# A change to a kernel

A Trainium2 kernel in raw Bass. Each change is traced through the code before it is run; then its result is given, and at the end why.

## The inputs

The reference program's inputs, by name, type and shape:

~~~text
L0_attn_X: float32 [32, 256, 128]
L0_attn_Wq: float32 [128, 64]
L0_attn_Wk: float32 [128, 64]
L0_attn_Wv: float32 [128, 128]
L0_ffn_classifier_weight: float32 [40, 128]
L0_ffn_e_score_correction_bias: float32 [40]
L0_ffn_gate_up_proj: float32 [40, 128, 128]
L0_ffn_down_proj: float32 [32, 128, 64]
L1_attn_xk: float32 [4, 128, 128]
L1_attn_xv: float32 [4, 128, 128]
L1_attn_time_decay: float32 [128, 1]
L1_attn_time_first: float32 [128, 1]
L1_attn_time_mix_k: float32 [1, 1, 128]
L1_attn_time_mix_v: float32 [1, 1, 128]
L1_attn_time_mix_r: float32 [1, 1, 128]
L1_attn_Wk: float32 [128, 128]
L1_attn_Wv: float32 [128, 128]
L1_attn_Wr: float32 [128, 128]
L1_attn_Wo: float32 [128, 128]
L1_ffn_q_w: float32 [128, 128]
L1_ffn_k_w: float32 [128, 128]
L1_ffn_v_w: float32 [128, 128]
L1_ffn_out_w: float32 [128, 128]
L1_ffn_gate_w: float32 [128, 128]
L1_ffn_gate_b: float32 [128]
L1_ffn_scale_w: float32 [16, 8]
L1_ffn_n1_g: float32 [128]
L1_ffn_n1_b: float32 [128]
L1_ffn_n2_g: float32 [128]
L1_ffn_n2_b: float32 [128]
L1_ffn_moe_gate_w: float32 [128, 8]
L1_ffn_moe_gate_b: float32 [8]
L1_ffn_w1: float32 [8, 128, 256]
L1_ffn_b1: float32 [8, 256]
L1_ffn_ln_g: float32 [8, 256]
L1_ffn_ln_b: float32 [8, 256]
L1_ffn_w2: float32 [8, 256, 128]
L1_ffn_b2: float32 [8, 128]
L1_ffn_res_scale: float32 [8]
~~~

## The kernel

This version passes the check below. Parts that the changes do not touch are left out, as marked.

~~~python
from contextlib import ExitStack, contextmanager
import concourse.bass as bass
from concourse import mybir
F32 = mybir.dt.float32
F32R = mybir.dt.float32r
BF16 = mybir.dt.bfloat16
I32 = mybir.dt.int32
U32 = mybir.dt.uint32
ALU = mybir.AluOpType
ACT = mybir.ActivationFunctionType
AX = mybir.AxisListType
P = 128
D = 128
EPS = 1e-5
BIG = 3e38
RSQRT_SEED = 1597463007.0
TOKEN_ROW = D + 4
RESULT_ROW = D + 2
def after(eng, sem, count):
    if isinstance(count, int) and count <= 0:
        return
    eng.wait_ge(sem, count)
@contextmanager
def semaphores(nc, phase, names):
    sems = [nc.alloc_semaphore(f"{k}_{phase}") for k in names]
    yield dict(zip(names, sems))
    nc.clear_and_free_semaphores(sems)
    nc.all_engine_barrier()
class Chain:
    def __init__(self, eng, sem, per, turn=None):
        self.eng, self.sem, self.per, self.turn = eng, sem, per, turn
    def begin(self, round_):
        self.base, self.n = round_ * self.per, 0
    def step(self, ins, between=None):
        self.n += 1
        ins.then_inc(self.sem, 1)
        if between is not None:
            next(between, None)
        self.eng.wait_ge(self.sem, self.base + self.n)
    def step_apart(self, ins):
        self.step(ins)
        self.eng.sem_inc(self.turn, 1)
    def end(self):
        assert self.n == self.per, (self.n, self.per)
PEELED = 3
def slots(eng, n, body, ahead=1):
    turns = max(0, (n - ahead - PEELED) // 2)
    looped = range(PEELED, PEELED + 2 * turns)
    more = (True,) * (ahead - 1)
    for t in range(-ahead, n + 1):
        if t not in looped:
            body(t, t % 2, t > 0, 0 <= t < n, *(0 <= t + k < n for k in range(1, ahead + 1)))
        elif t == PEELED:
            with eng.Fori(0, turns) as i:
                body(2 * i + PEELED, PEELED % 2, True, True, True, *more)
                body(2 * i + PEELED + 1, 1 - PEELED % 2, True, True, True, *more)
RSQRT_STEPS = 11
def rsqrt(v, step, y, a, t):
    step(v.tensor_scalar(t.bitcast(I32), a.bitcast(I32), 1, None, ALU.logical_shift_right))
    step(v.tensor_scalar(y.bitcast(I32), t.bitcast(I32), -1.0, RSQRT_SEED, ALU.mult, ALU.add))
    for _ in range(3):
        step(v.scalar_tensor_tensor(t, y, -0.5, y, ALU.mult, ALU.mult))
        step(v.tensor_tensor(t, t, a, ALU.mult))
        step(v.scalar_tensor_tensor(y, t, 1.5, y, ALU.add, ALU.mult))
def moments(v, step, n, st, mean, var, t):
    v.tensor_tensor(mean, st[1], st[4], ALU.add)
    v.tensor_tensor(t, st[1], st[4], ALU.subtract)
    step(v.tensor_tensor(var, st[2], st[5], ALU.add))
    v.scalar_tensor_tensor(t, t, 0.25, t, ALU.mult, ALU.mult)
    v.tensor_scalar(mean, mean, 0.5, None, ALU.mult)
    step(v.tensor_scalar(var, var, 1.0 / n, EPS, ALU.mult, ALU.add))
    step(v.tensor_tensor(var, var, t, ALU.add))
MOMENT_STEPS = 3
def both_moments(v, step, st, mean, var, t, parts):
    v.tensor_tensor(mean, st[1], st[4], ALU.add)
    v.tensor_tensor(t, st[1], st[4], ALU.subtract)
    step(v.tensor_tensor(var, st[2], st[5], ALU.add))
    v.scalar_tensor_tensor(t, t, 0.25, t, ALU.mult, ALU.mult)
    v.tensor_scalar(mean, mean, 0.5, None, ALU.mult)
    for n, f in parts:
        m = v.tensor_scalar(var[:, f], var[:, f], 1.0 / n, EPS, ALU.mult, ALU.add)
    step(m)
    step(v.tensor_tensor(var, var, t, ALU.add))
class Core:
    def __init__(self, nc, ctx, tiles):
        def sb(name, shape, dt=F32):
            return ctx.enter_context(nc.sbuf_tensor(name, shape, dt))
        self.nc, self.tiles = nc, tiles
        self.X = sb("X", [P, tiles, D])
        self.stats = sb("stats", [P, tiles, 6])
        self.mean = sb("mean", [P, tiles, 1])
        self.rstd = sb("rstd", [P, tiles, 1])
        self.ident = sb("ident", [P, P])
        self.identb = sb("identb", [P, P], BF16)
def norm_phase(nc, K, name):
    with ExitStack() as c:
        var = c.enter_context(nc.sbuf_tensor(f"var_{name}", [P, K.tiles, 1], F32))
        t = c.enter_context(nc.sbuf_tensor(f"t_{name}", [P, K.tiles, 1], F32))
# ... lines 99 to 101 left out
        def _(v):
            ch = Chain(v, s["norm_chain"], MOMENT_STEPS + RSQRT_STEPS)
            ch.begin(0)
            st = [K.stats[:, :, i:i + 1] for i in range(6)]
            moments(v, ch.step, D, st, K.mean[:], var[:], t[:])
            rsqrt(v, ch.step, K.rstd[:], var[:], t[:])
            ch.end()
class FfnWeights:
    def __init__(self, nc, K, c, cls_w, down):
        ET, H = cls_w.shape
        ER, _, I = down.shape
        pairs = ER // 2
        sb = lambda nm, s, dt=F32: c.enter_context(nc.sbuf_tensor(nm, s, dt))
        K.ER, K.ET, K.I, K.pairs = ER, ET, I, pairs
        K.wg = [sb(f"wg{k}", [P, ER, I], F32R) for k in "hl"]
        K.wu = [sb(f"wu{k}", [P, ER, I], F32R) for k in "hl"]
        K.wd = sb("wd", [P, pairs, D])
        K.wc = sb("wc", [P, ET])
        K.bias = sb("cls_bias", [P, ET])
def prologue(nc, K, T, W):
    x_dram = T["L0_attn_X"]
    cls_w, cls_b, gate_up, down = (T[f"L0_ffn_{k}"] for k in ("classifier_weight", "e_score_correction_bias", "gate_up_proj", "down_proj"))
    ER, ET, I, pairs, H = K.ER, K.ET, K.I, K.pairs, D
    E, F = W.E, W.F
    T0 = K.tiles * P
    with ExitStack() as c:
        sb = lambda nm, s, dt=F32: c.enter_context(nc.sbuf_tensor(nm, s, dt))
# ... lines 129 to 133 left out
        ps = [c.enter_context(nc.psum_tensor(f"ps_w{i}", [P, 4, P], F32)) for i in range(2)]
# ... lines 135 to 142 left out
        MOE_LOADS = 16 * (1 + 5 + 5)
# ... lines 144 to 203 left out
        def places(k, j):
            if j < ER // 4:
                return ((K.wg[k][:, 4 * j:4 * j + 4, :], ps[j % 2][:, :, 0:I]),
                        (K.wu[k][:, 4 * j:4 * j + 4, :], ps[j % 2][:, :, I:2 * I]))
            p = 4 * (j - ER // 4)
            return ((K.wd[:, p:p + 4, :], ps[j % 2][:]),)
# ... lines 210 to 254 left out
def l0_ffn(nc, K, name):
    ER, ET, pairs = K.ER, K.ET, K.pairs
    G = 4
    N = G * P
    n = K.tiles // G
    TOPK, SCALE = 6, 2.5
    HB, LAG = 4, 2
    WIDE = 4
    TURN_W = 12
    PAD = 8 - TOPK
    with ExitStack() as c:
        sb = lambda nm, s, dt=F32: c.enter_context(nc.sbuf_tensor(f"{nm}_{name}", s, dt))
        ps = lambda nm, s, dt=F32: c.enter_context(nc.psum_tensor(f"{nm}_{name}", s, dt))
# ... lines 268 to 272 left out
        wrow = [nc.dram_tensor(f"wrow{i}_{name}", (ER, N), F32).ap() for i in range(2)]
# ... lines 274 to 308 left out
        def _(pool):
            def body(t, par, prev, cur, nxt):
                for p in range(pairs):
                    if nxt and p == 3:
                        pool.wait_ge(s["xT_ready"], t + 2)
                        pool.tensor_tensor(xTl[1 - par][:], xT[1 - par][:], xTh[1 - par][:].bitcast(F32),
                                           ALU.subtract).then_inc(s["xTl_ready"], 1)
            slots(pool, n, body)
        @block.tensor
        def _(pe):
            def product(to, w, x, start=True, stop=True):
                pe.matmul(to, w[0], x[0][:], start=start, stop=False)
                pe.matmul(to, w[0], x[1][:], start=False, stop=False)
                return pe.matmul(to, w[1], x[0][:], start=False, stop=stop)
# ... lines 323 to 365 left out
            def down(t, p):
                k = t * pairs + p
                pe.wait_ge(s["hid_done"], k + 1)
                pe.matmul(po[:], K.wd[:, p, :], hid[p % HB][:], start=(p == 0), stop=(p == pairs - 1)).then_inc(s["down_done"], 1)
# ... lines 370 to 396 left out
        def _(v):
# ... lines 398 to 401 left out
            def gate(t, p):
                k = t * pairs + p
                v.wait_ge(s["silu_done"], k + 1)
                v.wait_ge(s["up_done"], k + 1)
                v.tensor_tensor(gated[p % 2][:], silu[p % 2][:], pu[p % 2][:], ALU.mult).then_inc(s["gated_done"], 1)
            def weigh(t, p):
                k = t * pairs + p
                v.wait_ge(s["gated_done"], k + 1)
                v.wait_ge(s[f"wide_loaded{p % WIDE}"], 32 * (t * (pairs // WIDE) + p // WIDE + 1))
                after(v, s["down_done"], k - HB + 1)
                v.tensor_tensor(hid[p % HB][:], gated[p % 2][:], wide[p % WIDE][:], ALU.mult).then_inc(s["hid_done"], 1)
            def zero_experts(t, par):
                v.wait_ge(s["zero_ready"], t + 1)
                after(v, s["out_read"], t)
                for j in range(G):
                    m = v.tensor_scalar(y[:, j, :], xn[par][:, j, :], zero_w[par][:, j:j + 1], None, ALU.mult)
                m.then_inc(s["y_ready"], 1)
            def finish(t):
                out.begin(t)
                v.wait_ge(s["out_turned"], t + 1)
                v.wait_ge(s["y_ready"], t + 1)
                v.tensor_tensor(ysum[:], y[:], pm[:].rearrange("p (g d) -> p g d", g=G), ALU.add).then_inc(s["out_read"], 1)
                v.wait_ge(s["out_read"], t + 1)
            def write(t):
                out.step_apart(v.scalar_tensor_tensor(K.X[:, bass.ds(t * G, G), :], ysum[:], 0.5 * SCALE,
                                                      K.X[:, bass.ds(t * G, G), :], ALU.mult, ALU.add))
            def new_stats(t):
                for j in range(G):
                    m = v.bn_stats(K.stats[:, t * G + j, :], K.X[:, t * G + j, :])
                out.step(m)
                out.end()
            def norm(t, par):
                for j in range(G):
                    m = v.tensor_scalar(xn[par][:, j, :], K.X[:, t * G + j, :], K.mean[:, t * G + j, :],
                                        K.rstd[:, t * G + j, :], ALU.subtract, ALU.mult)
                m.then_inc(s["xn_ready"], 1)
            def center(t):
                route.begin(t)
                pl = pm[:, 0:G * ET].rearrange("p (g e) -> p g e", g=G)
                v.wait_ge(s["logits_done"], t + 1)
                route.step(v.tensor_reduce(rmax[:], pl, AX.X, ALU.max))
                v.tensor_tensor(logit[:], pl, rmax[:, :, None].to_broadcast([P, G, ET]),
                                ALU.subtract).then_inc(s["logits_read"], 1)
            def softmax(t):
                v.wait_ge(s["exp_done"], t + 1)
                route.step(v.tensor_reduce(rsum[:], expd[:], AX.X, ALU.add))
                route.step(v.reciprocal(rinv[:], rsum[:]))
                route.step(v.tensor_tensor(score[:], expd[:], rinv[:, :, None].to_broadcast([P, G, ET]), ALU.mult))
                route.step_apart(v.tensor_tensor(biased[:, :, 0:ET], score[:],
                                                 K.bias[:, None, :].to_broadcast([P, G, ET]), ALU.add))
            def topk(t):
                for j in range(G):
                    m = v.max(top8[:, j, :], biased[:, j, :])
                route.step_apart(m)
            def strike(t):
                for j in range(G):
                    m = v.match_replace(struck[:, j, :], top8[:, j, :], biased[:, j, :], -BIG)
                route.step(m)
                v.scalar_tensor_tensor(w[:], struck[:, :, 0:ET], -BIG / 2, score[:], ALU.is_le, ALU.mult).then_inc(s["w_ready"], 1)
            def zero_weight(t, par):
                v.wait_ge(s["w_ready"], t + 1)
                v.sem_inc(s["turn"], 1)
                v.tensor_reduce(zero_w[par][:], w[:, :, ER:ET], AX.X, ALU.add).then_inc(s["zero_ready"], 1)
                route.end()
# ... lines 466 to 494 left out
def l0_attention(nc, K, wq_d, wk_d, wv_d, seq, name):
    DQ = wq_d.shape[1]
    R = seq // P
    assert R == 2
    n = K.tiles // R
    W = P * (R * (R + 1) // 2)
    with ExitStack() as c:
        sb = lambda nm, s, dt=F32: c.enter_context(nc.sbuf_tensor(f"{nm}_{name}", s, dt))
        ps = lambda nm, s, dt=F32: c.enter_context(nc.psum_tensor(f"{nm}_{name}", s, dt))
# ... lines 504 to 518 left out
        def _(sp):
            sp.dma_start(wq[:], wq_d).then_inc(s["w_loaded"], 16)
            sp.dma_start(wk[:], wk_d).then_inc(s["w_loaded"], 16)
            sp.dma_start(wv[:], wv_d).then_inc(s["w_loaded"], 16)
        @block.gpsimd
        def _(pool):
            pool.memset(mask[:], 0.0).then_inc(s["mask_zero"], 1)
            pool.wait_ge(s["mask_zero"], 1)
            for col in (0, 2 * P):
                m = pool.affine_select(out=mask[:, col:col + P], in_=mask[:, col:col + P], compare_op=ALU.is_ge,
                                       fill=-BIG, base=0, pattern=[[-1, P]], channel_multiplier=1)
            m.then_inc(s["mask_set"], 1)
# ... lines 531 to 596 left out
        def _(v):
# ... lines 598 to 600 left out
            def body(t, par, prev, cur, nxt, pre):
# ... lines 602 to 615 left out
                if prev:
# ... lines 617 to 621 left out
                    for j in range(R):
                        i = (t - 1) * R + j
                        m = v.scalar_tensor_tensor(K.X[:, i, :], pO[:, j, :], rinv[:, j:j + 1], K.X[:, i, :], ALU.mult, ALU.add)
                    m.then_inc(s["x_written"], 1)
                    v.wait_ge(s["x_written"], t)
                    v.sem_inc(s["turn"], 1)
                    for j in range(R):
# ... lines 629 to 634 left out
def rwkv(nc, K, T, seq, name):
    R = seq // P
    n = K.tiles // R
    CLAMP, KEPS = 60.0, 1e-8
    with ExitStack() as c:
        sb = lambda nm, s, dt=F32: c.enter_context(nc.sbuf_tensor(f"{nm}_{name}", s, dt))
        ps = lambda nm, s, dt=F32: c.enter_context(nc.psum_tensor(f"{nm}_{name}", s, dt))
# ... lines 642 to 662 left out
        def _(sp):
            for i, w in enumerate(("Wk", "Wv", "Wr", "Wo")):
                sp.dma_start(raw[:, i, :], T[f"L1_attn_{w}"]).then_inc(s["loaded"], 16)
            for i, w in enumerate(("k", "v", "r")):
                sp.dma_start(mix[:, i:i + 1], T[f"L1_attn_time_mix_{w}"].rearrange("a b c -> c (a b)")).then_inc(s["loaded"], 16)
            sp.dma_start(tdec[:], T["L1_attn_time_decay"]).then_inc(s["loaded"], 16)
            sp.dma_start(first[:], T["L1_attn_time_first"]).then_inc(s["loaded"], 16)
        LOADS = 16 * 9
# ... lines 671 to 734 left out
        def _(v):
            v.memset(keps[:], KEPS).then_inc(s["shift_set"], 1)
            v.scalar_tensor_tensor(nmean[:], K.mean[:], -1.0, K.rstd[:], ALU.mult, ALU.mult).then_inc(s["shift_set"], 1)
            for i in range(2):
                v.memset(xs[i][:, 0:1], 0.0)
# ... lines 740 to 752 left out
            def body(t, par, prev, cur, nxt, pre):
# ... lines 754 to 776 left out
                if prev:
                    v.wait_ge(s["out_done"], t)
                    v.tensor_tensor(K.X[:, bass.ds((t - 1) * R, R), :], pO[:], K.X[:, bass.ds((t - 1) * R, R), :],
                                    ALU.add).then_inc(s["x_written"], 1)
                    v.wait_ge(s["x_written"], t)
                    v.sem_inc(s["turn"], 1)
                    for j in range(R):
                        v.bn_stats(K.stats[:, (t - 1) * R + j, :], K.X[:, (t - 1) * R + j, :])
            slots(v, n, body, ahead=2)
HEADS_A_GROUP = 4
ROWS = P // HEADS_A_GROUP
def l1_ffn(nc, K, T, W, seq, name):
    with ExitStack() as c:
        Y = c.enter_context(nc.sbuf_tensor(f"Y_{name}", [P, K.tiles, TOKEN_ROW], F32))
        l1_attention(nc, K, Y, T, seq, name + "a")
        norm_phase(nc, K, name + "n")
        l1_experts(nc, K, Y, T, W, name + "e")
def l1_attention(nc, K, Y, T, seq, name):
    H, HD = T["L1_ffn_scale_w"].shape
    R = seq // P
    assert R == 2 and H * HD == D and 3 * HD < ROWS
    n = K.tiles // R
    HG = HEADS_A_GROUP
    NG = H // HG
    HH = H // 2
    USED = 3 * HD
    LAST = P - 1
    WEIGH_SLOTS = (6, 11, 14)
    PB = 8
    SM = float(HD) ** -0.5
    QC, KC, ZC, VC = 0, D, 2 * D, 2 * D + H
    WIDTH = 3 * D + H
    BAND_DMAS, ROW_DMAS = 16 * HG, 16
    with ExitStack() as c:
        sb = lambda nm, s, dt=F32: c.enter_context(nc.sbuf_tensor(f"{nm}_{name}", s, dt))
        ps = lambda nm, s, dt=F32: c.enter_context(nc.psum_tensor(f"{nm}_{name}", s, dt))
# ... lines 813 to 840 left out
        LOADS = 16 * 7
# ... lines 842 to 850 left out
            def bands(t, half):
                sp.wait_ge(s["qT_ready"], 2 * t + half + 1)
                after(sp, s["scores_done"], H * (t - 2) + HH * (half + 1) if t >= 2 else 0)
                f = slice(2 * half, 2 * half + 2)
                for i in range(HG):
                    band = slice(ROWS * i, ROWS * i + USED)
                    sp.dma_start(qD[t % 2][band, f, i, :].bitcast(F32), qT[half][band, :, :].bitcast(F32)).then_inc(s[f"qD_loaded{half}"], 16)
# ... lines 858 to 872 left out
            def max_rows(t, par, half):
                pool.wait_ge(s["mrow_ready"], 2 * t + half + 1)
                pool.sem_inc(s["pturn"], 1)
                f = slice(2 * half, 2 * half + 2)
                pool.dma_start(qD[par][LAST:P, f, :, :].rearrange("p g i q -> p (g i) q").bitcast(F32),
                               mrow[half][:].bitcast(F32)).then_inc(s[f"max_loaded{half}"], 16)
# ... lines 879 to 896 left out
            def scores(t, par, u):
                g, pair, kt, k = u // HG, u // 2 % 2, u % 2, t * H + u
                if u == 0:
                    pe.wait_ge(s["max_loaded0"], ROW_DMAS * (t + 1))
                if u == HH:
                    pe.wait_ge(s["max_loaded1"], ROW_DMAS * (t + 1))
                after(pe, s["exp_done"], k - 1)
                pe.matmul(p2[u % 2][:], kT[par][:, g, kt * P:(kt + 1) * P], qD[par][:, g, 2 * pair:2 * pair + 2, :],
                          start=True, stop=True).then_inc(s["scores_done"], 1)
            def form_max(t, par, h):
                g, i, half = h // HG, h % HG, h // HH
                if h % HH == 0:
                    pe.wait_ge(s[f"qD_loaded{half}"], BAND_DMAS * (t + 1))
                    pe.wait_ge(s["kT_ready"], 2 * t + half + 1)
                after(pe, s["nmax_done"], t * H + h - 1)
                for r in range(R):
                    m = pe.matmul(p1[h % 2][:, r, :], qD[par][0:LAST, g, i, r * P:(r + 1) * P], kT[par][0:LAST, g, :],
                                  start=True, stop=True)
                m.then_inc(s["smax_done"], 1)
            def turn_rows(half):
                for r in range(R):
                    for g in range(2):
                        f = slice((2 * half + g) * HG, (2 * half + g + 1) * HG)
                        o = slice(g * seq + r * P, g * seq + (r + 1) * P)
                        pe.transpose(pA[:, 0, o], krow[:, r, f, :], K.ident[:])
                        m = pe.transpose(pA[:, 1, o], qrow[:, r, f, :], K.ident[:])
                m.then_inc(s["kq_turned"], 1)
            def turn_max(t, half):
                pe.wait_ge(s["nmax_done"], H * t + HH * (half + 1))
                for r in range(R):
                    m = pe.transpose(pC[0:HH, r * P:(r + 1) * P], nmax[:, r, HH * half:HH * (half + 1)], K.ident[:])
                m.then_inc(s["nmax_turned"], 1)
# ... lines 929 to 942 left out
            def turn_av(t, half):
                pe.wait_ge(s["av_ready"], 2 * t + half + 1)
                for r in range(R):
                    for g in range(2):
                        o = (r * 2 + g) * P
                        m = pe.transpose(pC[:, o:o + P], av[half][:, g, r * P:(r + 1) * P], K.ident[:])
                m.then_inc(s["av_turned"], 1)
# ... lines 950 to 1028 left out
        def _(act):
# ... lines 1030 to 1032 left out
            def twice(tile, step):
                v = tile[:].rearrange("p r h (k w) -> p (r h) k w", w=HD)
                return (v[:, :, 0:2, :] if step == 1 else v[:, :, 0:3:2, :]).bitcast(F32R)
            def body(t, par, prev, cur, nxt, pre):
                for b in range(H):
# ... lines 1038 to 1084 left out
                    if b == 12 and cur:
                        act.wait_ge(s["av_done"], H * t + HH)
                        after(act, s["av_turned"], 2 * t - 1 if prev else 0)
                        act.copy(av[0][:], pav[:]).then_inc(s["av_ready"], 1)
            slots(act, n, body, ahead=2)
        @block.vector
        def _(v):
            setup = Chain(v, s["set_chain"], 1)
            setup.begin(0)
            v.memset(qD[1][:].bitcast(F32), 0.0).then_inc(s["rows_zeroed"], 1)
            v.memset(mrow[0][:].bitcast(F32), 0.0).then_inc(s["rows_zeroed"], 1)
# ... lines 1096 to 1100 left out
            v.wait_ge(s["rows_zeroed"], 3)
            setup.end()
            def low(to, x, high):
                return v.tensor_tensor(to, x, high, ALU.subtract)
            def maxima(t, h):
                v.wait_ge(s["smax_done"], t * H + h + 1)
                if h % HH == 0:
                    after(v, s["nmax_turned"], 2 * (t - 1) + h // HH + 1)
                v.tensor_reduce(nmax[:, :, h], p1[h % 2][:], AX.X, ALU.max, negate=True).then_inc(s["nmax_done"], 1)
            def queries_turned(t, half):
                v.wait_ge(s["kq_turned"], 2 * t + half + 1)
                after(v, s[f"qD_loaded{half}"], BAND_DMAS * t)
                v.tensor_copy(qT[half][:].rearrange("p g q -> p (g q)"), pA[:, 1, :]).then_inc(s["qT_ready"], 1)
            def normalise(t, half):
                pv = pC[:].rearrange("p (r h w) -> p r h w", r=R, w=ROWS)
                k = 2 * t + half + 1
                v.wait_ge(s["av_turned"], k)
                v.reciprocal(rden[:], pv[:, :, :, HD]).then_inc(s["rden_ready"], 1)
                v.wait_ge(s["rden_ready"], k)
                if half == 0:
                    after(v, s["on_turned"], t)
                v.tensor_tensor(on[:, :, HH * HD * half:HH * HD * (half + 1)].rearrange("p r (h d) -> p r h d", d=HD),
                                pv[:, :, :, 0:HD], rden[:, :, :, None].to_broadcast([P, R, HH, HD]),
                                ALU.mult).then_inc(s["on_ready"], 1)
            def body(t, par, prev, cur, nxt, pre):
                for b in range(H):
                    if nxt:
                        maxima(t + 1, b)
                    if b == 0 and pre:
                        after(v, s["xn_turned"], t + 2)
                        after(v, s["y_formed"], t + 2)
                        for r in range(R):
                            m = v.tensor_scalar(xn[:, r, :], K.X[:, (t + 2) * R + r, :], K.mean[:, (t + 2) * R + r, :],
                                                K.rstd[:, (t + 2) * R + r, :], ALU.subtract, ALU.mult)
                        m.then_inc(s["xn_ready"], 1)
# ... lines 1136 to 1161 left out
                    if b == 14 and prev:
                        v.wait_ge(s["y_written"], t)
                        v.sem_inc(s["turn"], 1)
                        for r in range(R):
                            v.bn_stats(K.stats[:, (t - 1) * R + r, :], Y[:, (t - 1) * R + r, 0:D])
                    if b == 14 and cur:
                        normalise(t, 0)
            slots(v, n, body, ahead=2)
class ExpertWeights:
    def __init__(self, nc, c, T, tiles):
        self.E, _, self.F = T["L1_ffn_w1"].shape
        E, F = self.E, self.F
# ... lines 1174 to 1176 left out
        sb = lambda nm, s, dt=F32: c.enter_context(nc.sbuf_tensor(f"{nm}_moe", s, dt))
# ... lines 1178 to 1189 left out
        self.sorted = nc.dram_tensor("moe_sorted", (E * self.region + E * P, TOKEN_ROW), F32).ap()
        self.result = nc.dram_tensor("moe_result", (tiles * P + 2 * E * P, RESULT_ROW), F32).ap()
def l1_experts(nc, K, Y, T, W, name):
    E, F, FC = W.E, W.F, W.FC
# ... lines 1194 to 1196 left out
    Q = 4
    n2 = W.blocks // Q
    G3 = 8
    n3 = tiles // G3
    PAD = 6
    XB, YB, YG = 8, 3, 3
    assert tiles % G1 == 0 and W.blocks % Q == 0 and n2 % YB == 0
    with ExitStack() as c:
        sb = lambda nm, s, dt=F32: c.enter_context(nc.sbuf_tensor(f"{nm}_{name}", s, dt))
        ps = lambda nm, s, dt=F32: c.enter_context(nc.psum_tensor(f"{nm}_{name}", s, dt))
# ... lines 1207 to 1215 left out
        hsum, count = sb("hsum", [P, E]), sb("count", [P, n1 + 1, E], BF16)
        pos, pad_idx = sb("pos", [P, tiles], I32), sb("pad_idx", [P, E], I32)
        dv, ev, den = (sb(k, [P, tiles]) for k in ("dv", "ev", "den"))
        over, need, upto = sb("over", [P, E, tiles]), sb("need", [P, E]), sb("upto", [P, E])
        past, past_n = sb("past", [P, W.blocks, E]), sb("past_n", [P, W.blocks, E])
        owner, before, row = (sb(k, [P, W.blocks]) for k in ("owner", "before", "row"))
        owner_i, row_i = sb("owner_i", [P, W.blocks], I32), sb("row_i", [P, W.blocks], I32)
        own_hot = sb("own_hot", [E, W.blocks])
        par = sb("par", [P, 5, W.blocks])
        xb = [sb(f"xb{i}", [P, Q, TOKEN_ROW]) for i in range(XB)]
        xT = [sb(f"xT{i}", [P, Q * P]) for i in range(2)]
        hn = [sb(f"hn{i}", [P, Q, F]) for i in range(2)]
        gl = [sb(f"gl{i}", [P, FC, Q * P]) for i in range(2)]
        zt = sb("zt", [P, Q, D])
        yb = [sb(f"yb{i}", [P, Q, RESULT_ROW]) for i in range(YB)]
        st, mean, var, tt = sb("st", [P, 2 * Q, 6]), sb("mean", [P, 2 * Q, 1]), sb("var", [P, 2 * Q, 1]), sb("tt", [P, 2 * Q, 1])
        rstd, nmr = [sb(f"rstd{i}", [P, 2 * Q, 1]) for i in range(2)], [sb(f"nmr{i}", [P, Q, 1]) for i in range(2)]
        yg = [sb(f"yg{i}", [P, G3, RESULT_ROW]) for i in range(YG)]
        yn = [sb(f"yn{i}", [P, G3, D]) for i in range(2)]
        px = ps("px", [P, Q * P])
        ph = [ps(f"ph{i}", [P, Q, F]) for i in range(2)]
        pT = ps("pT", [P, FC, Q * P])
        py = ps("py", [P, Q, D])
        phx = [p[:].rearrange("p q f -> p (q f)") for p in ph]
        s = c.enter_context(semaphores(nc, name, (
            "w_loaded", "nm_ready", "ids_set", "filled_set", "xh_ready", "n1_chain", "x1_ready", "x1_turned", "x1T_ready", "logits_done", "route_chain", "hot_ready",
            "count_ready", "rank_done", "pos_chain", "pos_ready", "dv_ready", "ev_ready", "n_done", "pad_ready", "plan_chain",
            "plan_ready", "par_done", "par_ready", "scattered",
            *(f"xb_loaded{i}" for i in range(XB)), "x_turned", "xT_ready", "h_done", "h_chain", "st_ready", "hn_ready",
            "h_turned", "gl_ready", "y_done", "y_ready", "y_out0", "y_out1", "y_out2",
            "yg_loaded0", "yg_loaded1", "yg_loaded2", "weight_chain", "z_chain", "padded", "py_read", "yn_ready", "yp_ready", "x_written", "x_shifted")))
        block = c.enter_context(nc.Block())
        SCATTERS = 16 * tiles
        @block.gpsimd
        def _(pool):
            pool.iota(Y[:].bitcast(I32)[:, :, D:TOKEN_ROW], pattern=[[P, tiles], [0, TOKEN_ROW - D]], base=0,
                      channel_multiplier=1).then_inc(s["ids_set"], 1)
            pool.iota(filled[:], pattern=[[0, E], [P, tiles]], base=0, channel_multiplier=0,
                      allow_small_or_imprecise_dtypes=True).then_inc(s["filled_set"], 1)
            pool.wait_ge(s["ids_set"], 1)
            for u in range(n1):
                pool.wait_ge(s["pos_ready"], u + 1)
                for j in range(G1):
                    i = u * G1 + j
                    pool.indirect_dma_start(W.sorted, bass.IndirectOffsetOnAxis(pos[:, i:i + 1].bitcast(U32), 0),
                                            Y[:, i, :], None).then_inc(s["scattered"], 16)
            for k in range(n2):
                pool.wait_ge(s["y_ready"], k + 1)
                for q in range(Q):
                    pool.indirect_dma_start(W.result, bass.IndirectOffsetOnAxis(xb[k % XB][:, q, D:D + 1].bitcast(U32), 0),
                                            yb[k % YB][:, q, :], None).then_inc(s[f"y_out{k % YB}"], 16)
        @block.sync
        def _(sp):
            sp.dma_start(w1[:], T["L1_ffn_w1"].rearrange("e d f -> d e f")).then_inc(s["w_loaded"], 16)
            for f in range(FC):
                sp.dma_start(w2[:, f, :, :], T["L1_ffn_w2"][:, f * P:(f + 1) * P, :].rearrange("e f d -> f e d")).then_inc(s["w_loaded"], 16)
            sp.wait_ge(s["pad_ready"], 1)
            for e in range(E):
                at = sp.value_load(pad_idx[0:1, e:e + 1], min_val=0, max_val=E * W.region + E * P - P)
                sp.dma_start(W.sorted[bass.ds(at, P), :], W.pad_row[:, e, :]).then_inc(s["padded"], 16)
            sp.wait_ge(s["plan_ready"], 1)
            sp.wait_ge(s["padded"], 16 * E)
            sp.wait_ge(s["scattered"], SCATTERS)
            for k in range(n2):
                if k >= XB:
                    sp.wait_ge(s[f"y_out{(k - XB) % YB}"], 16 * Q * ((k - XB) // YB + 1))
                for q in range(Q):
                    at = sp.value_load(row_i[0:1, k * Q + q:k * Q + q + 1], min_val=0, max_val=E * W.region + E * P - P)
                    sp.dma_start(xb[k % XB][:, q, :], W.sorted[bass.ds(at, P), :]).then_inc(s[f"xb_loaded{k % XB}"], 16)
            for i in range(YB):
                sp.wait_ge(s[f"y_out{i}"], 16 * Q * (n2 // YB))
            res = W.result[0:tiles * P, :].rearrange("(t p) d -> p t d", p=P)
            for u in range(n3):
                after(sp, s["yn_ready"], u - YG + 1)
                sp.dma_start(yg[u % YG][:], res[:, u * G3:(u + 1) * G3, :]).then_inc(s[f"yg_loaded{u % YG}"], 16)
        @block.tensor
        def _(pe):
            def turn(u):
                pe.wait_ge(s["x1_ready"], u + 1)
                after(pe, s["x1T_ready"], u - 1)
                for j in range(G1):
                    m = pe.transpose(phx[u % 2][:, j * P:(j + 1) * P], Y[:, u * G1 + j, 0:D], K.ident[:])
                m.then_inc(s["x1_turned"], 1)
            def logits(u):
                pe.wait_ge(s["x1T_ready"], u + 1)
                after(pe, s["hot_ready"], u)
                for j in range(G1):
                    m = pe.matmul(px[:, j * E:(j + 1) * E], x1T[u % 2][:, j * P:(j + 1) * P], W.wr[:],
                                  start=True, stop=True)
                m.then_inc(s["logits_done"], 1)
            def ranks(u):
                pe.wait_ge(s["hot_ready"], u + 1)
                after(pe, s["count_ready"], u)
                after(pe, s["pos_ready"], u)
                out = py[:, 0, 0:G1 * E].rearrange("p (g e) -> p g e", g=G1)
                pe.matmul(out, W.earlier[:], hot[u % 2][:], start=True, stop=False)
                for d in range(1, G1):
                    pe.matmul(out[:, d:G1, :], W.ones[:], hot[u % 2][:, 0:G1 - d, :], start=False, stop=False)
                pe.matmul(out, W.ones[:], count[:, u:u + 1, :].to_broadcast([P, G1, E]), start=False,
                          stop=True).then_inc(s["rank_done"], 1)
# ... lines 1316 to 1325 left out
            for i in range(5):
                m = pe.matmul(pT[:, 0, i * W.blocks:(i + 1) * W.blocks],
                              W.rs[:] if i == 4 else W.gb[:, i // FC, i % FC * P:(i % FC + 1) * P], own_hot[:], start=True, stop=True)
            m.then_inc(s["par_done"], 1)
            pe.wait_ge(s["w_loaded"], 16 * (1 + FC))
            experts = {}
            def read_experts(k):
                experts[k] = nc.values_load_multi_w_load_instructions(
                    owner_i[0:1, k * Q:(k + 1) * Q], engines=[mybir.EngineType.PE], min_val=0, max_val=E - 1,
                    skip_runtime_bounds_check_because="owner_i is the minimum of a count of experts and E - 1")[1]
            def turn_in(k):
                pe.wait_ge(s[f"xb_loaded{k % XB}"], 16 * Q * (k // XB + 1))
                after(pe, s["xT_ready"], k)
                for q in range(Q):
                    m = pe.transpose(px[:, q * P:(q + 1) * P], xb[k % XB][:, q, 0:D], K.ident[:])
                m.then_inc(s["x_turned"], 1)
            def first(k):
                read_experts(k)
                pe.wait_ge(s["xT_ready"], k + 1)
                after(pe, s["hn_ready"], k - 1)
                for q in range(Q):
                    e = experts[k][q]
                    pe.matmul(ph[k % 2][:, q, :], W.ones3[:], W.b3[:, bass.ds(e, 1), 0:F].rearrange("k a f -> k (a f)"),
                              start=True, stop=False)
                    m = pe.matmul(ph[k % 2][:, q, :], xT[k % 2][:, q * P:(q + 1) * P],
                                  w1[:, bass.ds(e, 1), :].rearrange("p a f -> p (a f)"), start=False, stop=True)
                    if q % 2:
                        m.then_inc(s["h_done"], 1)
            def turn_hidden(k):
                pe.wait_ge(s["hn_ready"], k + 1)
                after(pe, s["gl_ready"], k)
                for q in range(Q):
                    for f in range(FC):
                        m = pe.transpose(pT[:, f, q * P:(q + 1) * P], hn[k % 2][:, q, f * P:(f + 1) * P], K.ident[:])
                m.then_inc(s["h_turned"], 1)
            def second(k):
                pe.wait_ge(s["gl_ready"], k + 1)
                after(pe, s["py_read"], k)
                for q in range(Q):
                    e = experts[k][q]
                    pe.matmul(py[:, q, :], W.ones3[:], W.b3[:, bass.ds(e, 1), F:F + D].rearrange("k a f -> k (a f)"),
                              start=True, stop=False)
                    for f in range(FC):
                        m = pe.matmul(py[:, q, :], gl[k % 2][:, f, q * P:(q + 1) * P],
                                      w2[:, f, bass.ds(e, 1), :].rearrange("p a f -> p (a f)"), start=False, stop=(f == FC - 1))
                m.then_inc(s["y_done"], 1)
            for k in range(-1, n2 + 2):
                if k + 1 < n2:
                    turn_in(k + 1)
                if 0 <= k < n2:
                    first(k)
                if 1 <= k <= n2:
                    turn_hidden(k - 1)
                if k >= 2:
                    second(k - 2)
        @block.scalar
        def _(act):
            def normalize(u):
                after(act, s["x1_ready"], u - 1)
                for j in range(G1):
                    i = u * G1 + j
                    m = act.activation(xh[u % 2][:, j, :], Y[:, i, 0:D], ACT.Identity, bias=nmean[:, i, :], scale=K.rstd[:, i, :])
                m.then_inc(s["xh_ready"], 1)
            def turned(u):
                act.wait_ge(s["x1_turned"], u + 1)
                after(act, s["logits_done"], u - 1)
                act.copy(x1T[u % 2][:], phx[u % 2]).then_inc(s["x1T_ready"], 1)
            act.wait_ge(s["nm_ready"], 1)
            for u in range(n1 + 2):
# ... lines 1395 to 1398 left out
                if u >= 2:
                    tok = slice((u - 2) * G1, (u - 1) * G1)
                    act.wait_ge(s["dv_ready"], u - 1)
                    act.activation(ev[:, tok], dv[:, tok], ACT.Exp).then_inc(s["ev_ready"], 1)
            act.wait_ge(s["par_done"], 1)
            act.copy(par[:], pT[:, 0, 0:5 * W.blocks].rearrange("p (i b) -> p i b", i=5)).then_inc(s["par_ready"], 1)
            act.wait_ge(s["par_ready"], 1)
            for k in range(-1, n2 + 1):
                if k + 1 < n2:
                    act.wait_ge(s["x_turned"], k + 2)
                    after(act, s["h_done"], k * Q // 2)
                    act.copy(xT[(k + 1) % 2][:], px[:]).then_inc(s["xT_ready"], 1)
                if k >= 1:
                    act.wait_ge(s["h_turned"], k)
                    after(act, s["y_done"], k - 2)
                    for q in range(Q):
                        b = (k - 1) * Q + q
# ... lines 1416 to 1418 left out
                    m.then_inc(s["gl_ready"], 1)
                if 0 <= k < n2:
                    act.wait_ge(s["st_ready"], k + 1)
                    after(act, s["h_turned"], k - 1)
                    for q in range(Q):
# ... lines 1424 to 1426 left out
            for u in range(n3):
                act.wait_ge(s[f"yg_loaded{u % YG}"], 16 * (u // YG + 1))
                after(act, s["x_written"], u - 1)
                for j in range(G3):
                    m = act.activation(yn[u % 2][:, j, :], yg[u % YG][:, j, 0:D], ACT.Identity, bias=yg[u % YG][:, j, D + 1:D + 2],
                                       scale=yg[u % YG][:, j, D:D + 1])
                m.then_inc(s["yn_ready"], 1)
        @block.vector
        def _(v):
            v.memset(logit[:], BIG)
            v.memset(st[:], 1.0)
            v.memset(count[:, 0, :], 0.0)
            v.scalar_tensor_tensor(nmean[:], K.mean[:], -1.0, K.rstd[:], ALU.mult, ALU.mult).then_inc(s["nm_ready"], 1)
            nch = Chain(v, s["n1_chain"], 1)
            rch = Chain(v, s["route_chain"], 6)
            pch = Chain(v, s["pos_chain"], 2)
            def affine(u):
                v.wait_ge(s["xh_ready"], u + 1)
                nch.begin(u)
                nch.step(v.tensor_tensor(xh[u % 2][:], xh[u % 2][:], W.n1g[:, None, :].to_broadcast([P, G1, D]), ALU.mult))
                v.tensor_tensor(Y[:, u * G1:(u + 1) * G1, 0:D], xh[u % 2][:], W.n1b[:, None, :].to_broadcast([P, G1, D]),
                                ALU.add).then_inc(s["x1_ready"], 1)
            def route(u):
                rch.begin(u)
                tok = slice(u * G1, (u + 1) * G1)
                v.wait_ge(s["logits_done"], u + 1)
                rch.step(v.tensor_tensor(logit[:, :, 0:E],
# ... lines 1454 to 1470 left out
                v.wait_ge(s["count_ready"], u + 1)
                rch.end()
            wch = Chain(v, s["weight_chain"], 3)
            def weight(u):
                wch.begin(u)
                tok = slice(u * G1, (u + 1) * G1)
                v.wait_ge(s["ev_ready"], u + 1)
                wch.step(v.tensor_scalar(den[:, tok], ev[:, tok], 1.0, None, ALU.add))
                wch.step(v.reciprocal(den[:, tok], den[:, tok]))
                if u == 0:
                    v.wait_ge(s["ids_set"], 1)
                wch.step(v.scalar_tensor_tensor(Y[:, tok, D + 1], ev[:, tok], 1.0, den[:, tok], ALU.add, ALU.mult))
                wch.end()
            def place(u):
                pch.begin(u)
                tok = slice(u * G1, (u + 1) * G1)
                v.wait_ge(s["rank_done"], u + 1)
                pch.step(v.tensor_tensor(ranked[:], py[:, 0, 0:G1 * E].rearrange("p (g e) -> p g e", g=G1), hot[u % 2][:], ALU.mult))
                pch.step(v.tensor_reduce(rank[:], ranked[:], AX.X, ALU.add))
                v.scalar_tensor_tensor(pos[:, tok], chosen[:, tok], float(W.region), rank[:], ALU.mult, ALU.add).then_inc(s["pos_ready"], 1)
                pch.end()
            for u in range(n1 + 2):
                if u < n1:
                    affine(u)
                if 1 <= u <= n1:
                    route(u - 1)
                if u >= 2:
                    weight(u - 2)
                    place(u - 2)
                if u < n1:
                    tok = slice(u * G1, (u + 1) * G1)
                    v.tensor_tensor(K.X[:, tok, :], K.X[:, tok, :], W.n2b[:, None, :].to_broadcast([P, G1, D]),
                                    ALU.add).then_inc(s["x_shifted"], 1)
            ch = Chain(v, s["plan_chain"], 9)
            ch.begin(0)
            v.wait_ge(s["n_done"], 1)
            v.wait_ge(s["filled_set"], 1)
            pn = px[:, 256:256 + E]
            v.tensor_tensor(pad_idx[:], pn, W.pad_pos[:], ALU.add).then_inc(s["pad_ready"], 1)
            ch.step(v.tensor_tensor(over[:], filled[:], pn[:, :, None].to_broadcast([P, E, tiles]), ALU.is_lt))
            ch.step(v.tensor_reduce(need[:], over[:], AX.X, ALU.add))
            ch.step(v.tensor_tensor_scan(upto[:], W.ones8[:], need[:], 0.0, ALU.mult, ALU.add))
            ch.step(v.tensor_tensor(past[:], W.block_no[:, :, None].to_broadcast([P, W.blocks, E]),
                                    upto[:, None, :].to_broadcast([P, W.blocks, E]), ALU.is_ge))
            ch.step(v.tensor_reduce(owner[:], past[:], AX.X, ALU.add))
            ch.step(v.tensor_tensor(past_n[:], past[:], need[:, None, :].to_broadcast([P, W.blocks, E]), ALU.mult))
            ch.step(v.tensor_reduce(before[:], past_n[:], AX.X, ALU.add))
            ch.step(v.tensor_tensor(before[:], W.block_no[:], before[:], ALU.subtract))
            ch.step(v.scalar_tensor_tensor(row[:], owner[:], float(W.region // P), before[:], ALU.mult, ALU.add))
            v.tensor_scalar(owner_i[:], owner[:], float(E - 1), None, ALU.min)
            v.tensor_scalar(own_hot[:], owner[0:E, :], W.own[:], None, ALU.is_equal)
            v.tensor_scalar(row_i[:], row[:], float(P), None, ALU.mult).then_inc(s["plan_ready"], 1)
            ch.end()
            v.wait_ge(s["par_ready"], 1)
            zch = Chain(v, s["z_chain"], 2)
            hch = Chain(v, s["h_chain"], 1 + MOMENT_STEPS + RSQRT_STEPS)
            for k in range(n2 + 3):
                hch.begin(k)
                j = k - 3
                if j >= 0:
                    zch.begin(j)
                    if j >= YB:
                        v.wait_ge(s[f"y_out{j % YB}"], 16 * Q * (j // YB))
                    v.wait_ge(s["y_done"], j + 1)
                    for q in range(Q):
                        m = v.scalar_tensor_tensor(zt[:, q, :], py[:, q, :], par[:, 4, j * Q + q:j * Q + q + 1],
                                                   xb[j % XB][:, q, 0:D], ALU.mult, ALU.add)
                    m.then_inc(s["py_read"], 1)
                    v.wait_ge(s["py_read"], j + 1)
                    for q in range(Q):
                        m = v.scalar_tensor_tensor(yb[j % YB][:, q, 0:D], zt[:, q, :], xb[j % XB][:, q, D + 1:D + 2],
                                                   xb[j % XB][:, q, 0:D], ALU.mult, ALU.add)
                    zch.step(m)
                    for q in range(Q):
                        m = v.bn_stats(st[:, Q + q, :], yb[j % YB][:, q, 0:D])
                if k < n2:
                    for q in range(Q):
                        if q % 2 == 0:
                            v.wait_ge(s["h_done"], (k * Q + q) // 2 + 1)
                        m = v.bn_stats(st[:, q, :], ph[k % 2][:, q, :])
                hch.step(m)
                both_moments(v, hch.step, [st[:, :, i:i + 1] for i in range(6)], mean[:], var[:], tt[:], ((F, slice(0, Q)), (D, slice(Q, 2 * Q))))
                r = rstd[k % 2]
                rsqrt(v, hch.step, r[:], var[:], tt[:])
                if k < n2:
                    v.scalar_tensor_tensor(nmr[k % 2][:], mean[:, 0:Q, :], -1.0, r[:, 0:Q, :], ALU.mult, ALU.mult).then_inc(s["st_ready"], 1)
                if j >= 0:
                    v.tensor_copy(yb[j % YB][:, :, D:D + 1], r[:, Q:2 * Q, :])
                    zch.step(v.scalar_tensor_tensor(yb[j % YB][:, :, D + 1:D + 2], mean[:, Q:2 * Q, :], -1.0, r[:, Q:2 * Q, :],
                                                    ALU.mult, ALU.mult))
                    zch.end()
                    v.sem_inc(s["y_ready"], 1)
                hch.end()
            v.wait_ge(s["x_shifted"], n1)
            def scale(u):
                v.wait_ge(s["yn_ready"], u + 1)
                v.tensor_tensor(yn[u % 2][:], yn[u % 2][:], W.n2g[:, None, :].to_broadcast([P, G3, D]), ALU.mult).then_inc(s["yp_ready"], 1)
            def add(u):
                tok = slice(u * G3, (u + 1) * G3)
                v.wait_ge(s["yp_ready"], u + 1)
                v.tensor_tensor(K.X[:, tok, :], K.X[:, tok, :], yn[u % 2][:], ALU.add).then_inc(s["x_written"], 1)
            def new_stats(u):
                v.wait_ge(s["x_written"], u + 1)
                for j in range(G3):
                    v.bn_stats(K.stats[:, u * G3 + j, :], K.X[:, u * G3 + j, :])
            for u in range(n3 + 1):
                if u < n3:
                    scale(u)
                if u >= 1:
                    new_stats(u - 1)
                if u < n3:
                    add(u)
def macaron_kernel(nc, T, out):
    x = T["L0_attn_X"]
    B, S, _ = x.shape
    with ExitStack() as ctx:
        K = Core(nc, ctx, B * S // P)
        W = ExpertWeights(nc, ctx, T, K.tiles)
        with ExitStack() as weights:
            FfnWeights(nc, K, weights, T["L0_ffn_classifier_weight"], T["L0_ffn_down_proj"])
            prologue(nc, K, T, W)
            norm_phase(nc, K, "n1")
            l0_ffn(nc, K, "f1")
            norm_phase(nc, K, "n2")
            l0_attention(nc, K, T["L0_attn_Wq"], T["L0_attn_Wk"], T["L0_attn_Wv"], S, "a1")
            norm_phase(nc, K, "n3")
# ... lines 1597 to 1604 left out
def store_phase(nc, K, out):
    with ExitStack() as c:
        s = c.enter_context(semaphores(nc, "store", ("stored",)))
        block = c.enter_context(nc.Block())
        @block.sync
        def _(sp):
            sp.dma_start(out.rearrange("b (t p) d -> p (b t) d", p=P), K.X[:]).then_inc(s["stored"], 16)
            sp.wait_ge(s["stored"], 16)
_INS = ["L0_attn_X", "L0_attn_Wq", "L0_attn_Wk", "L0_attn_Wv", "L0_ffn_classifier_weight",
# ... lines 1614 to 1619 left out
def kernel(**inputs):
# ... lines 1621 to 1626 left out
    for name in _INS:
# ... lines 1628 to 1631 left out
        args[name] = nc.dram_tensor(f"in_{name}_dram", a.shape, _mybir.dt.from_np(a.dtype), kind="ExternalInput").ap()
    shape = inputs["L0_attn_X"].shape
    out = nc.dram_tensor("out_0_dram", shape, _mybir.dt.float32, kind="ExternalOutput").ap()
# ... lines 1635 to 1638 left out
~~~

## The check

Each version is built for the chip and then run in the instruction-level simulator with its race detector on. The run must end, and the outputs must be finite and agree with the reference within bounds. A version can fail by a data race, a semaphore race, a deadlock, NaN or inf, wrong values, a read of memory that it has not written, or a refusal by the build. The simulator fills memory that was never written with NaN and refuses most reads of bytes that still belong to an earlier tile. The race detector takes semaphore waits and drains, with what follows from them, as order. Queue order serves between TensorE's matmuls and transposes, except in the row-tile case below; on another engine it does not order a compute instruction's write after an earlier compute instruction's read, whatever the distance. It also counts as data races, when nothing orders them, two engines on one PSUM bank and 32-partition quadrant, reads included; two matmuls from different row tiles of one tiling mode into one bank and quadrant; and two Pool instructions in which different Q7 cores both read or both write the same 16 partitions, the cores being counted from each operand's start partition. A wait on an engine's compute instruction covers its earlier compute instructions. Most reads of SBUF or PSUM bytes last written under another tensor's name are refused, padding included.

## Change 1, to the kernel above

~~~diff
--- before.py
+++ after.py
@@ -1243,7 +1243,7 @@
             "plan_ready", "par_done", "par_ready", "scattered",
             *(f"xb_loaded{i}" for i in range(XB)), "x_turned", "xT_ready", "h_done", "h_chain", "st_ready", "hn_ready",
             "h_turned", "gl_ready", "y_done", "y_ready", "y_out0", "y_out1", "y_out2",
-            "yg_loaded0", "yg_loaded1", "yg_loaded2", "weight_chain", "z_chain", "padded", "py_read", "yn_ready", "yp_ready", "x_written", "x_shifted")))
+            "yg_loaded0", "yg_loaded1", "yg_loaded2", "weight_chain", "sum_formed", "sum_stats", "h_stats", "padded", "py_read", "yn_ready", "yp_ready", "x_written", "x_shifted")))
         block = c.enter_context(nc.Block())
         SCATTERS = 16 * tiles
         @block.gpsimd
@@ -1522,44 +1522,59 @@
             v.tensor_scalar(row_i[:], row[:], float(P), None, ALU.mult).then_inc(s["plan_ready"], 1)
             ch.end()
             v.wait_ge(s["par_ready"], 1)
-            zch = Chain(v, s["z_chain"], 2)
-            hch = Chain(v, s["h_chain"], 1 + MOMENT_STEPS + RSQRT_STEPS)
-            for k in range(n2 + 3):
+            def results(j):
+                if j >= YB:
+                    v.wait_ge(s[f"y_out{j % YB}"], 16 * Q * (j // YB))
+                v.wait_ge(s["y_done"], j + 1)
+                for q in range(Q):
+                    m = v.scalar_tensor_tensor(zt[:, q, :], py[:, q, :], par[:, 4, j * Q + q:j * Q + q + 1],
+                                               xb[j % XB][:, q, 0:D], ALU.mult, ALU.add)
+                    if q == Q - 1:
+                        m.then_inc(s["py_read"], 1)
+                    yield
+                v.wait_ge(s["py_read"], j + 1)
+                for q in range(Q):
+                    m = v.scalar_tensor_tensor(yb[j % YB][:, q, 0:D], zt[:, q, :], xb[j % XB][:, q, D + 1:D + 2],
+                                               xb[j % XB][:, q, 0:D], ALU.mult, ALU.add)
+                    if q == Q - 1:
+                        m.then_inc(s["sum_formed"], 1)
+                    yield
+                v.wait_ge(s["sum_formed"], j + 1)
+                for q in range(Q):
+                    m = v.bn_stats(st[:, Q + q, :], yb[j % YB][:, q, 0:D])
+                    if q == Q - 1:
+                        m.then_inc(s["sum_stats"], 1)
+                    yield
+            hch = Chain(v, s["h_chain"], MOMENT_STEPS + RSQRT_STEPS)
+            for k in range(n2 + 4):
                 hch.begin(k)
-                j = k - 3
-                if j >= 0:
-                    zch.begin(j)
-                    if j >= YB:
-                        v.wait_ge(s[f"y_out{j % YB}"], 16 * Q * (j // YB))
-                    v.wait_ge(s["y_done"], j + 1)
-                    for q in range(Q):
-                        m = v.scalar_tensor_tensor(zt[:, q, :], py[:, q, :], par[:, 4, j * Q + q:j * Q + q + 1],
-                                                   xb[j % XB][:, q, 0:D], ALU.mult, ALU.add)
-                    m.then_inc(s["py_read"], 1)
-                    v.wait_ge(s["py_read"], j + 1)
-                    for q in range(Q):
-                        m = v.scalar_tensor_tensor(yb[j % YB][:, q, 0:D], zt[:, q, :], xb[j % XB][:, q, D + 1:D + 2],
-                                                   xb[j % XB][:, q, 0:D], ALU.mult, ALU.add)
-                    zch.step(m)
-                    for q in range(Q):
-                        m = v.bn_stats(st[:, Q + q, :], yb[j % YB][:, q, 0:D])
+                i, j = k - 4, k - 3
+                between = results(j) if 0 <= j < n2 else iter(())
                 if k < n2:
                     for q in range(Q):
                         if q % 2 == 0:
                             v.wait_ge(s["h_done"], (k * Q + q) // 2 + 1)
                         m = v.bn_stats(st[:, q, :], ph[k % 2][:, q, :])
-                hch.step(m)
-                both_moments(v, hch.step, [st[:, :, i:i + 1] for i in range(6)], mean[:], var[:], tt[:], ((F, slice(0, Q)), (D, slice(Q, 2 * Q))))
+                    m.then_inc(s["h_stats"], 1)
+                    v.wait_ge(s["h_stats"], k + 1)
+                else:
+                    v.wait_ge(s["st_ready"], n2)
+                    v.wait_ge(s["y_ready"], i)
+                if i >= 0:
+                    v.wait_ge(s["sum_stats"], i + 1)
+                def step(ins):
+                    hch.step(ins, between)
+                both_moments(v, step, [st[:, :, f:f + 1] for f in range(6)], mean[:], var[:], tt[:], ((F, slice(0, Q)), (D, slice(Q, 2 * Q))))
                 r = rstd[k % 2]
-                rsqrt(v, hch.step, r[:], var[:], tt[:])
+                rsqrt(v, step, r[:], var[:], tt[:])
                 if k < n2:
                     v.scalar_tensor_tensor(nmr[k % 2][:], mean[:, 0:Q, :], -1.0, r[:, 0:Q, :], ALU.mult, ALU.mult).then_inc(s["st_ready"], 1)
-                if j >= 0:
-                    v.tensor_copy(yb[j % YB][:, :, D:D + 1], r[:, Q:2 * Q, :])
-                    zch.step(v.scalar_tensor_tensor(yb[j % YB][:, :, D + 1:D + 2], mean[:, Q:2 * Q, :], -1.0, r[:, Q:2 * Q, :],
-                                                    ALU.mult, ALU.mult))
-                    zch.end()
-                    v.sem_inc(s["y_ready"], 1)
+                if i >= 0:
+                    v.tensor_copy(yb[i % YB][:, :, D:D + 1], r[:, Q:2 * Q, :])
+                    v.scalar_tensor_tensor(yb[i % YB][:, :, D + 1:D + 2], mean[:, Q:2 * Q, :], -1.0, r[:, Q:2 * Q, :],
+                                           ALU.mult, ALU.mult).then_inc(s["y_ready"], 1)
+                for _ in between:
+                    pass
                 hch.end()
             v.wait_ge(s["x_shifted"], n1)
             def scale(u):
~~~

### Trace

1. The hunks.
 - Semaphore list: `z_chain` goes; `sum_formed`, `sum_stats`, `h_stats` come, a net two more.
 - New generator `results(j)`: waits `y_out`, `y_done`; four writes of `zt`, four of `yb[j % YB][:, q, 0:D]`, four `bn_stats` into `st[:, Q + q, :]`, with `py_read`, `sum_formed`, `sum_stats`.
 - `hch` drops from 15 to 14 steps a round; the loop runs to `n2 + 4` with `i = k - 4`, `j = k - 3`.
 - `bn_stats` of `ph` gets `h_stats`; rounds `k >= n2` wait on `st_ready` and `y_ready` instead. A `sum_stats` wait guards block i.
 - `both_moments` and `rsqrt` take a `step` that advances the generator between issue and wait.
 - Columns D and D+1 are written for block i, one round later; `y_ready` moves from a `sem_inc` to the last instruction. The generator is drained after that.

2. Step count. `both_moments` steps three times (var, the last part, var plus t). `rsqrt` steps 1 + 1 + 9 = 11. The total is 14 = `MOMENT_STEPS + RSQRT_STEPS`, so `assert self.n == self.per` holds, and waits run from 14k + 1 to 14k + 14. Generator steps do not touch `h_chain`.

3. Placement of the generator's pieces. `Chain.step` issues `ins`, calls `next(between, None)`, then waits. Hence steps 1-4 carry `zt` q = 0..3, steps 5-8 `yb` q = 0..3, steps 9-12 `bn_stats` q = 0..3, and step 13 ends the generator. `for _ in between: pass` finds nothing left.

4. Do the late `bn_stats` overwrite `st[:, Q:2Q]` while `both_moments` reads it? The three reads of `st` (mean, t, var) are issued by step 1, whose wait covers var and the earlier two. The new writes start in step 9. In round 3 (j = 0) the reads see the memset 1.0 and the writes come later. Round 4 has i = 0 and waits `sum_stats` >= 1 before reading. The last round k = n2 + 3 waits `sum_stats` >= n2, which results(n2 - 1) gave in round n2 + 2. Read and write are apart in both directions.

5. Inside `results`: `zt` is read only after `py_read` >= j + 1, raised by q = 3 and covering q = 0..2. `yb` is read by `bn_stats` after `sum_formed` >= j + 1. The next round writes `zt` again; its readers were covered by that same `sum_formed` wait. Interleaved chain instructions touch mean, var, tt and rstd, none of which the generator uses.

6. `mean`, `var`, `tt` across rounds. The first write of round k is `mean`, last read by `nmr` and by the D+1 column of round k - 1. VectorE queue order gives no write-after-read order to the detector. For k < n2, `m.then_inc(s["h_stats"], 1)` is on an instruction issued after those readers, and the wait for k + 1 covers them. For k = n2: `st_ready` >= n2 covers `nmr` of round n2 - 1, and `y_ready` >= n2 - 4 covers block n2 - 5, written in round n2 - 1. For k = n2 + 3: `y_ready` >= n2 - 1 covers block n2 - 2 of round n2 + 2. The count fits at each end. `var` and `tt` were last read in waited steps.

7. Does ScalarE still read `rstd[k % 2]` when a tail round rewrites it? The ScalarE lines for `hn` are left out; taking them as the readers of `rstd` and `nmr`, block k - 2 is the concern. For k < n2 the `h_done` wait implies `first(k)`, which waited `hn_ready` >= k - 1. At k = n2 no `h_done` comes, and the former `y_done` wait at the head of the round is gone. It now sits in step 1: results(n2 - 3) waits `y_done` >= n2 - 2. `rsqrt` writes `y` only in step 5. PE issued `second(n2 - 3)` after `turn_hidden(n2 - 2)`, which waited `hn_ready` >= n2 - 1, so the read is finished. At k = n2 + 1, `y_done` >= n2 - 1 likewise follows `turn_hidden(n2 - 1)` and `hn_ready` >= n2. Rounds n2 + 2 and n2 + 3 have no ScalarE reader left. VectorE's own reads of `rstd` two rounds earlier are covered by step 6. The shifted wait still arrives early enough.

8. `yb` slots, YB = 3. Round k fills slot (k - 3) % 3 and finishes columns D, D+1 of slot (k - 4) % 3, which differ. results(3), in round 6, waits `y_out0` >= 64; block 0's `y_ready` was raised in round 4. In general block j - 3 is released in round j + 1 and awaited in round j + 3, so no cycle arises. Writing columns D and D+1 of block i follows the same `y_out` wait, already made by results(i). The scatter of block j cannot add to `y_out` before results(j) has seen the full 64 of block j - 3, so no increment of a later block fills a count.

9. `y_ready` on the last `scalar_tensor_tensor`: its completion covers the `tensor_copy` before it, and columns 0:D were awaited through `sum_formed` and `sum_stats`. The Pool scatter reads D + 2 columns, all written. Its inputs `r[:, Q:2 * Q, :]` and `mean[:, Q:2 * Q, :]` come from waited steps of this round, which used block i's statistics. The pairing of i with `st` is right.

10. Deadlock. In round k VectorE waits `h_done` from `first(k)`, then `y_done` >= k - 2 from `second(k - 3)`, issued in PE turn k - 1. That needs `gl_ready` >= k - 2 and `py_read` >= k - 3, the latter from round k - 1. PE's `second(k - 2)`, at the end of turn k, needs `py_read` >= k - 2, given in step 4 of round k, while `first(k)` stands earlier in the same turn. `turn_hidden(k - 1)` needs `hn_ready` k, through `st_ready` k from round k - 1. `st_ready` k + 1 lies behind `y_done` k - 2, which rests on ScalarE turn k - 2. SP's load of block k + 1 needs the scatter of block k - 7, released in round k - 3. Every edge points backwards.

11. `xb[j % XB]`, XB = 8, is overwritten only after `y_out` of its block, hence after results(j) and the Pool index read. PSUM: the `py` reads lie between `y_done` and `py_read`, and `ph` reads are covered by `st_ready` before PE's reuse. No new bank pairing appears, and every operand keeps a form it had: one PSUM input with SBUF inputs.

12. Semaphores: the phase has about 60 names against the 256 on the core, of which some are reserved. `sum_stats`, `h_stats`, `sum_formed` and `st_ready` reach n2 and are all awaited before the clear. Values: the tail rounds reuse old `st[:, 0:Q]`, finite, and its results are unused.

13. Weighing. No fault was found. The riskiest access is the tail rewrite of `rstd` while ScalarE may read it; `v.wait_ge(s["y_done"], j + 1)`, reached in step 1 ahead of the write in step 5, closes it. Next is the reuse of `mean`, closed by the `h_stats` wait and by the tail's `st_ready` and `y_ready` waits. The forecast is a pass.

Verdict before the run: it passes the check (chance of passing: 91 in 100).

### Result

The version passed the check. It also gave the right result on a Trainium2 chip.

## Why change 1 passed

A near version failed with a data race:

~~~text
RaceCondition: Single-core race (core 0)
WRITE(mean_g1e) without proper synchronization with prior op READ(mean_g1e) which is DVE instruction #4430, but this WRITE is only synchronized with DVE instructions through #4429.
Prior Instruction I-19729 : DVE TensorScalarPtr wait:S[h_chain_g1e]>=252 out=[dt.float32@nmr1_g1e_set:[[4, 128], [1, 4]]] in=[dt.float32@mean_g1e_set:[[8, 128], [1, 4]], -1, dt.float32@rstd1_g1e_set:[[8, 128], [1, 4]]] op0=AluOpType.mult reverse0=False op1=AluOpType.mult reverse1=False apply_transpose=False is_tensor_scalar_addr=False is_scalar_tensor_tensor=True is_tensor_tensor_scan=False negate_second_output=False  update:S[st_ready_g1e]++1
[cut]
~~~

From that version to this one:

~~~diff
--- before.py
+++ after.py
@@ -1558,4 +1558,7 @@
                     m.then_inc(s["h_stats"], 1)
                     v.wait_ge(s["h_stats"], k + 1)
+                else:
+                    v.wait_ge(s["st_ready"], n2)
+                    v.wait_ge(s["y_ready"], i)
                 if i >= 0:
                     v.wait_ge(s["sum_stats"], i + 1)
~~~

The change takes `bn_stats` out of `hch`. In the old code `hch.step(m)` waited at the head of every round for an instruction issued after the last readers of `mean`. The rule is the check's: on VectorE, queue order does not order a write after an earlier read; a wait on a compute instruction covers its engine's earlier ones.

For `k < n2`, `v.wait_ge(s["h_stats"], k + 1)` does that work. The tail has no such `bn_stats`, so `v.wait_ge(s["st_ready"], n2)` covers the `nmr` read and `v.wait_ge(s["y_ready"], i)` the column D+1 read.

The near version lacks that `else`. Its message names the reader: `h_chain_g1e` >= 252 is 14 × 18, the end of round 17. Its output is `nmr1`, it updates `st_ready_g1e`, and it reads four of the eight `mean` columns. The unordered write is likely the first `tensor_tensor` into `mean` in round 18, so n2 = 18. There i = 14, and `sum_stats` >= 15 was already met in step 12 of round 17, before the `nmr` instruction. Order thus stops at #4429, one short of #4430. The `y_ready` wait (>= 14 in round 18) matters for the column reads in later tail rounds too; no run isolates it.

The trace in hindsight. The forecast was right. Step 6 decided it: it names `mean` as the first write, the `nmr` and D+1 reads as the last, and both tail waits with counts that hold for n2 = 18: `st_ready` 18 and `y_ready` 14 in round 18, `y_ready` 17 in round 21. Step 7 rests on the left-out ScalarE lines for the readers of `rstd`; the pass settles that doubt for the simulator. Step 13 ranks `rstd` above `mean`, while the near run failed on `mean`, its second choice. The pass also bears out the absence of a cycle argued in step 10.

To carry over. When a change removes a waited instruction from the head of a VectorE round, list the unwaited last readers of each scratch tensor and find, for the tail rounds separately, a wait on those readers or on a compute instruction issued after them, or an explicit drain.
